# A change to a kernel

A Trainium2 kernel in raw Bass. Each change is traced through the code before it is run; then its result is given, and at the end why.

## The inputs

From the reference program:

~~~python
kernel_name = 'mk_dlrm_tower_d1_rec_r8_8e6c21'
~~~

The reference program's inputs, by name, type and shape:

~~~text
r_dense_features: float32 [2048, 128]
ids: int32 [2048, 26]
tbl_0: float32 [12500, 128]
tbl_1: float32 [1250, 128]
tbl_2: float32 [12500, 128]
tbl_3: float32 [125000, 128]
tbl_4: float32 [12500, 128]
tbl_5: float32 [12500, 128]
tbl_6: float32 [1000, 128]
tbl_7: float32 [1250, 128]
tbl_8: float32 [1250, 128]
tbl_9: float32 [1000, 128]
tbl_10: float32 [1250, 128]
tbl_11: float32 [12500, 128]
tbl_12: float32 [1250, 128]
tbl_13: float32 [12500, 128]
tbl_14: float32 [12500, 128]
tbl_15: float32 [1000, 128]
tbl_16: float32 [1000, 128]
tbl_17: float32 [1000, 128]
tbl_18: float32 [1000, 128]
tbl_19: float32 [12500, 128]
tbl_20: float32 [1000, 128]
tbl_21: float32 [1250, 128]
tbl_22: float32 [1000, 128]
tbl_23: float32 [1250, 128]
tbl_24: float32 [1250, 128]
tbl_25: float32 [1000, 128]
W_top1: float32 [607, 512]
b_top1: float32 [512]
W_top2: float32 [512, 256]
b_top2: float32 [256]
W_top3: float32 [256, 1]
~~~

## The kernel

This version passes the check below.

~~~python
from contextlib import ExitStack
import concourse.bass as bass
from concourse import mybir
F32 = mybir.dt.float32
F32R = mybir.dt.float32r
I32 = mybir.dt.int32
ALU = mybir.AluOpType
ACT = mybir.ActivationFunctionType
P = 128
LOOKED_UP = (6, 9, 15, 16, 17, 18, 20)
GATHERED = tuple(f for f in range(26) if f not in LOOKED_UP)
FEATURES = 1 + len(GATHERED) + len(LOOKED_UP)
ROWS = 1 + len(GATHERED)
LOOKUPS = len(LOOKED_UP)
PAIRS = FEATURES * (FEATURES - 1) // 2
LATER = FEATURES - 1
BANK = 512
TILES = 4
CHUNK = TILES * P
GROUP = 4
GROUPS = P // GROUP
TALL = GROUP * FEATURES
QUAD = 32
ACROSS = (GROUP - 1) * QUAD + QUAD - 4
TURN = BANK // P
TURNS = -(-ROWS // TURN)
UNIT = 8
UNITS = GROUPS // UNIT
COLS_TURNS = -(-LATER // TURN)
K_PAIRS = 3
PK = PAIRS // K_PAIRS
K1 = 1 + K_PAIRS
K_ROWS = 8
HOTS = LOOKUPS * K_ROWS
H1_SLOTS = 2
HOT_SLOTS = 4
ID_SLOTS = 2
RING = 3
BLOCKS = {
    ("unit", 2, 0): 4, ("unit", 2, 1): 4, ("unit", 2, 2): 4, ("unit", 2, 3): 4,
    ("unit", 3, 0): 4, ("unit", 3, 1): 4, ("unit", 3, 2): 4, ("unit", 3, 3): 4,
    ("columns", 6): 4, ("pairs", 2): 4,
    ("layer1", 0): 4, ("layer1", 1): 4, ("layer1", 2): 4, ("layer1", 3): 4,
}
FIRST_HOTS = ("unit", 1, 2)
LATE = 4
assert sum(BLOCKS.values()) == HOTS and sum(n for step, n in BLOCKS.items() if step[0] == "unit") == LATE * K_ROWS
STEPS = ([("unit", t, u) for t in range(TILES) for u in range(UNITS)] + [("columns", g) for g in range(COLS_TURNS)]
         + [("pairs", k) for k in range(K_PAIRS)] + [("layer1", n) for n in range(4)])
LAYER2_AFTER = ((), (0,), (), (1, 2))
DMA = 16
SPREAD = 112
def offset(row):
    return row * FEATURES - row * (row + 1) // 2
def turn_range(g):
    return g * TURN, min((g + 1) * TURN, ROWS)
def turns_before(u, awaited):
    if awaited and u >= UNITS - 1:
        return range(TURNS - 1, TURNS - 1 + (u == UNITS))
    return range(-(-u * TURNS // UNITS), min(-(-(u + 1) * TURNS // UNITS), TURNS))
def blocks_before(step):
    return sum(BLOCKS.get(before, 0) for before in STEPS[:STEPS.index(step)])
def blocks_after(*step):
    return range(blocks_before(step), blocks_before(step) + BLOCKS.get(step, 0))
def hots_after(*step):
    ahead = [min(n + HOT_SLOTS, HOTS) for n in (blocks_before(step), blocks_before(step) + BLOCKS.get(step, 0))]
    if STEPS.index(step) <= STEPS.index(FIRST_HOTS):
        return range(ahead[1] if step == FIRST_HOTS else 0)
    return range(ahead[0], ahead[1])
def dlrm_tower(nc, dense, ids, ids_t, tables, w1, b1, w2, b2, w3, out):
    B, D = dense.shape
    H1, H2 = w1.shape[1], w2.shape[1]
    N1, N2 = H1 // P, H2 // P
    chunks = B // CHUNK
    RK = tables[LOOKED_UP[0]].shape[0] // K_ROWS
    assert D == P and PK * K_PAIRS == PAIRS and B % CHUNK == 0
    assert all(tables[f].shape[0] == RK * K_ROWS for f in LOOKED_UP) and K_ROWS % HOT_SLOTS == 0
    first_pair, dense_again = D, D + PAIRS
    ALL_TURNS, ALL_UNITS = TILES * TURNS, TILES * UNITS
    COLS_STEPS = (-(-COLS_TURNS // 2), COLS_TURNS // 2)
    with ExitStack() as ctx:
        def sb(name, shape, dt=F32):
            return ctx.enter_context(nc.sbuf_tensor(name, shape, dt))
        def sem(name):
            return ctx.enter_context(nc.semaphore(name))
        ident = sb("ident", [P, P])
        w1_hi = sb("w1_hi", [P, K1, H1], F32R)
        w1_lo = sb("w1_lo", [P, K1, H1], F32R)
        w2_hi = sb("w2_hi", [P, N1, H2], F32R)
        w2_lo = sb("w2_lo", [P, N1, H2], F32R)
        w3_sb = sb("w3_sb", [P, N2])
        b1_sb = sb("b1_sb", [P, N1])
        b2_sb = sb("b2_sb", [P, N2])
        table_hi = sb("table_hi", [RK, LOOKUPS, K_ROWS, D], F32R)
        table_lo = sb("table_lo", [RK, LOOKUPS, K_ROWS, D], F32R)
        row_number = sb("row_number", [RK, K_ROWS])
        row_number_int = sb("row_number_int", [RK, K_ROWS], I32)
        index = sb("index", [P, chunks * TILES, 26], I32)
        rows = sb("rows", [P, RING, ROWS, D])
        turned = sb("turned", [P, 2, GROUPS, TALL])
        table_ids = sb("table_ids", [P, ID_SLOTS, CHUNK], I32)
        one_hot = sb("one_hot", [RK, HOT_SLOTS, CHUNK], F32R)
        looked_up = sb("looked_up", [P, LOOKUPS, CHUNK])
        input_hi = sb("input_hi", [P, K1, CHUNK], F32R)
        input_lo = sb("input_lo", [P, K1, CHUNK], F32R)
        gram = sb("gram", [P, TILES * GROUPS, LATER])
        h1_hi = sb("h1_hi", [P, H1_SLOTS, CHUNK], F32R)
        h1_lo = sb("h1_lo", [P, H1_SLOTS, CHUNK], F32R)
        h2 = sb("h2", [P, N2, CHUNK])
        pairs = turned[:, (TILES - 1) % 2].rearrange("p i f -> p (i f)")[:, 0:GROUP * PAIRS].rearrange("p (q f) -> p q f", q=GROUP)
        h1_whole = gram[:].rearrange("p a f -> p (a f)")[:, 0:N1 * CHUNK].rearrange("p (n b) -> p n b", n=N1)
        y = h2[0:1, 0, :]
        raw = [room[0:RK, n * K_ROWS * D:(n + 1) * K_ROWS * D]
               for room in (turned[:].rearrange("p a i f -> p (a i f)"), h2[:].rearrange("p n b -> p (n b)"))
               for n in range(room.shape[1] // (K_ROWS * D))][0:LOOKUPS]
        w1_raw = gram[:].rearrange("p a f -> p (a f)")[:, 0:(K1 + 1) * H1].rearrange("p (k n) -> p k n", k=K1 + 1)
        w2_raw = looked_up[:, LOOKUPS - 2:LOOKUPS].rearrange("p s b -> p (s b)")
        assert N1 * H2 == 2 * CHUNK
        turn_bank = [ctx.enter_context(nc.psum_tensor(f"turn_bank{i}", [P, TURN, P], F32)) for i in range(2)]
        gram_bank = [ctx.enter_context(nc.psum_tensor(f"gram_bank{i}", [P, BANK], F32)) for i in range(2)]
        spare_bank = [ctx.enter_context(nc.psum_tensor(f"spare_bank{i}", [P, BANK], F32)) for i in range(2)]
        late_bank = [ctx.enter_context(nc.psum_tensor(f"late_bank{i}", [P, BANK], F32)) for i in range(2)]
        ident_made = sem("ident_made")
        numbers_made = sem("numbers_made")
        numbers_ready = sem("numbers_ready")
        weights_loaded = sem("weights_loaded")
        table_loaded = [sem(f"table_loaded{s}") for s in range(LOOKUPS)]
        table_rest_loaded = [sem(f"table_rest_loaded{s}") for s in range(LOOKUPS)]
        hi_made = sem("hi_made")
        lo_made = sem("lo_made")
        w1_merged = sem("w1_merged")
        w1_hi_made = sem("w1_hi_made")
        w1_lo_made = sem("w1_lo_made")
        w2_hi_made = sem("w2_hi_made")
        w2_lo_made = sem("w2_lo_made")
        index_loaded = [sem(f"index_loaded{i}") for i in range(2)]
        dense_loaded = [sem(f"dense_loaded{i}") for i in range(RING)]
        ids_loaded = [sem(f"ids_loaded{s}") for s in range(LOOKUPS)]
        gathered = [[sem(f"gathered{i}_{g}") for g in range(TURNS)] for i in range(RING)]
        one_hot_made = sem("one_hot_made")
        one_hot_used = sem("one_hot_used")
        found_copied = sem("found_copied")
        found_placed = sem("found_placed")
        rows_turned = sem("rows_turned")
        rows_copied = sem("rows_copied")
        gram_done = sem("gram_done")
        gaps_cleared = sem("gaps_cleared")
        gram_copied = [sem(f"gram_copied{i}") for i in range(2)]
        cols_turned = sem("cols_turned")
        cols_copied = [sem(f"cols_copied{i}") for i in range(2)]
        pairs_turned = sem("pairs_turned")
        pairs_hi_made = sem("pairs_hi_made")
        pairs_split = sem("pairs_split")
        dense_hi_made = sem("dense_hi_made")
        dense_split = sem("dense_split")
        h1_summed = sem("h1_summed")
        h1_made = sem("h1_made")
        h1_hi_made = sem("h1_hi_made")
        h1_split = sem("h1_split")
        h1_used = sem("h1_used")
        h2_summed = sem("h2_summed")
        h2_made = sem("h2_made")
        y_summed = sem("y_summed")
        y_copied = sem("y_copied")
        stored = sem("stored")
        w1_rows = w1[first_pair:first_pair + PAIRS, :].rearrange("(k p) n -> p k n", p=PK)
        weight_loads = [
            (w1_raw[:, 0, :], w1[0:D, :]),
            (w1_raw[0:PK, 1:K1, :], w1_rows),
            (w1_raw[:, K1, :], w1[dense_again:dense_again + D, :]),
            (w2_raw.rearrange("p (k n) -> p k n", k=N1), w2.rearrange("(k p) n -> p k n", p=P)),
            (w3_sb[:], w3),
            (b1_sb[:], b1),
            (b2_sb[:], b2),
        ]
        index_tiles = ids.rearrange("(n p) f -> p n f", p=P)
        dense_tiles = dense.rearrange("(n p) d -> n p d", p=P)
        free_bank = [bank[:] for bank in (*gram_bank, *spare_bank)]
        whole_turn_bank = [turn_bank[i][:].rearrange("p f b -> p (f b)") for i in range(2)]
        cols_bank = [*whole_turn_bank, *free_bank, whole_turn_bank[0]]
        pairs_bank = free_bank[0:K_PAIRS]
        h1_bank = [late_bank[n % 2][:] for n in range(N1)]
        h2_bank = [free_bank[K_PAIRS], free_bank[0]]
        y_bank = late_bank[0][0:1, :]
        assert len(cols_bank) == COLS_TURNS and len(h2_bank) == N2 and len(LAYER2_AFTER) == N1
        def copy_products(engine, c, n):
            mine = int(engine is nc.scalar)
            copy = nc.scalar.copy if mine else nc.vector.tensor_copy
            engine.wait_ge(gram_done, c * ALL_UNITS + n + 1)
            of = gram_bank[mine][0:ACROSS, 0:UNIT * LATER].rearrange("p (k f) -> p k f", k=UNIT)
            copy(gram[0:ACROSS, n * UNIT:(n + 1) * UNIT, :], of).then_inc(gram_copied[mine], 1)
        def copy_cols(engine, c, g):
            copy = nc.scalar.copy if g % 2 else nc.vector.tensor_copy
            if g < 2:
                engine.wait_ge(dense_split, (c + 2) * TILES)
            engine.wait_ge(cols_turned, c * COLS_TURNS + g + 1)
            for i in range(g * TURN, min((g + 1) * TURN, LATER)):
                of = cols_bank[g][:, i % TURN * P:(i % TURN + 1) * P].rearrange("p (q f) -> p q f", q=GROUP)
                last = copy(pairs[:, :, offset(i):offset(i + 1)], of[:, :, i + 1:FEATURES])
            last.then_inc(cols_copied[g % 2], 1)
        def found_bank(s):
            return late_bank[s % 2][:] if s < LATE else whole_turn_bank[(s + 1) % 2]
        def height(k):
            return P if k == 0 else PK
        block = ctx.enter_context(nc.Block())
        @block.sync
        def _(sp):
            def load_dense(c, t):
                n = c * TILES + t
                if n >= RING:
                    sp.wait_ge(rows_turned, (n - RING) * TURNS + 1)
                sp.dma_start(rows[:, n % RING, 0, :], dense_tiles[n]).then_inc(dense_loaded[n % RING], DMA)
            def load_ids(c, s):
                lookup = c * LOOKUPS + s
                if lookup >= ID_SLOTS:
                    sp.wait_ge(one_hot_made, (lookup - ID_SLOTS + 1) * K_ROWS)
                sp.dma_start(table_ids[:, lookup % ID_SLOTS, :],
                             ids_t[LOOKED_UP[s], c * CHUNK:(c + 1) * CHUNK].partition_broadcast(P)).then_inc(ids_loaded[s], DMA)
            def load_table(s):
                of = tables[LOOKED_UP[s]].rearrange("(p k) d -> p (k d)", k=K_ROWS)
                sp.dma_start(raw[s][0:SPREAD], of[0:SPREAD]).then_inc(table_loaded[s], DMA)
                sp.dma_start(raw[s][SPREAD:RK], of[SPREAD:RK]).then_inc(table_rest_loaded[s], DMA)
            def store(c):
                sp.wait_ge(y_copied, c + 2)
                sp.dma_start(out[c * CHUNK:(c + 1) * CHUNK, :].rearrange("b n -> n b"), y).then_inc(stored, DMA)
            sp.dma_start(index[:, 0:1, :], index_tiles[:, 0:1, :]).then_inc(index_loaded[0], DMA)
            load_ids(0, 0)
            load_table(0)
            load_dense(0, 0)
            sp.dma_start(index[:, 1:, :], index_tiles[:, 1:, :]).then_inc(index_loaded[1], DMA)
            load_table(1)
            load_ids(0, 1)
            for s in range(2, LOOKUPS):
                load_table(s)
            load_dense(0, 1)
            load_ids(0, ID_SLOTS)
            for to, of in weight_loads:
                sp.dma_start(to, of).then_inc(weights_loaded, DMA)
            load_dense(0, 2)
            for s in range(ID_SLOTS + 1, LOOKUPS):
                load_ids(0, s)
            load_dense(0, 3)
            for c in range(1, chunks):
                for s in range(ID_SLOTS):
                    load_ids(c, s)
                load_dense(c, 0)
                load_dense(c, 1)
                load_ids(c, ID_SLOTS)
                load_dense(c, 2)
                for s in range(ID_SLOTS + 1, LOOKUPS):
                    load_ids(c, s)
                load_dense(c, 3)
                store(c - 1)
            store(chunks - 1)
            sp.wait_ge(stored, (chunks + 1) * DMA)
        @block.gpsimd
        def _(pool):
            pool.memset(ident[:], 0.0).then_inc(ident_made, 1)
            pool.iota(row_number_int[:], pattern=[[1, K_ROWS]], base=0, channel_multiplier=K_ROWS).then_inc(numbers_made, 1)
            pool.wait_ge(ident_made, 1)
            pool.affine_select(out=ident[:], in_=ident[:], compare_op=ALU.not_equal, fill=1.0, base=0,
                               pattern=[[-1, P]], channel_multiplier=1).then_inc(ident_made, 1)
            for t in range(chunks * TILES):
                if t < 2:
                    pool.wait_ge(index_loaded[t], DMA)
                for n, f in enumerate(GATHERED):
                    if t >= RING and (n == 0 or (n + 1) % TURN == 0):
                        pool.wait_ge(rows_turned, (t - RING) * TURNS + (n + 1) // TURN + 1)
                    pool.indirect_dma_start(
                        out=rows[:, t % RING, n + 1, :], out_offset=None, in_=tables[f],
                        in_offset=bass.IndirectOffsetOnAxis(ap=index[:, t, f:f + 1], axis=0),
                    ).then_inc(gathered[t % RING][(n + 1) // TURN], DMA)
        @block.tensor
        def _(pe):
            def look_up(c, blocks):
                for n in blocks:
                    s, k = divmod(n, K_ROWS)
                    if k == 0 and s >= LATE:
                        pe.wait_ge(rows_copied, (c + 1) * ALL_TURNS)
                    if k == 0 and s >= 2:
                        pe.wait_ge(found_copied, (c + 1) * LOOKUPS + s - 1)
                    pe.wait_ge(one_hot_made, c * HOTS + n + 1)
                    hot = one_hot[:, n % HOT_SLOTS, :]
                    bank = found_bank(s)
                    pe.matmul(bank, table_hi[:, s, k, :], hot, start=k == 0, stop=False)
                    pe.matmul(bank, table_lo[:, s, k, :], hot, start=False, stop=k == K_ROWS - 1).then_inc(one_hot_used, 1)
            def turn_rows(c, t, turns):
                i, times = (c * TILES + t) % RING, (c * TILES + t) // RING + 1
                for g in turns:
                    n = t * TURNS + g
                    f0, f1 = turn_range(g)
                    if g == 0:
                        pe.wait_ge(dense_loaded[i], times * DMA)
                        pe.wait_ge(found_copied, (c + 2) * LOOKUPS)
                    pe.wait_ge(gathered[i][g], times * DMA * (f1 - f0 - (g == 0)))
                    pe.wait_ge(rows_copied, (c + 1) * ALL_TURNS + n - 1)
                    for f in range(f0, f1):
                        last = pe.transpose(turn_bank[n % 2][:, f - f0, :], rows[:, i, f, :], ident[:])
                    last.then_inc(rows_turned, 1)
            def products(c, t, u):
                if u == 0:
                    pe.wait_ge(rows_copied, (c + 1) * ALL_TURNS + (t + 1) * TURNS)
                    pe.wait_ge(found_placed, (c + 1) * TILES + t + 1)
                n = t * UNITS + u
                pe.wait_ge(gram_copied[n % 2], (c + 1) * (ALL_UNITS // 2) + n // 2)
                for k in range(UNIT):
                    for q in range(GROUP):
                        sample = turned[:, t % 2, u * UNIT + k, q * FEATURES:(q + 1) * FEATURES]
                        last = pe.matmul(gram_bank[n % 2][q * QUAD:q * QUAD + FEATURES, k * LATER:(k + 1) * LATER],
                                         sample, sample[:, 0:LATER], start=True, stop=True)
                last.then_inc(gram_done, 1)
            def turn_products(c, g):
                if g == 0:
                    for i in range(2):
                        pe.wait_ge(gram_copied[i], (c + 2) * (ALL_UNITS // 2))
                if g == COLS_TURNS - 1:
                    pe.wait_ge(cols_copied[0], c * COLS_STEPS[0] + 1)
                for i in range(g * TURN, min((g + 1) * TURN, LATER)):
                    last = pe.transpose(cols_bank[g][:, i % TURN * P:i % TURN * P + ACROSS], gram[0:ACROSS, :, i],
                                        ident[0:ACROSS, 0:ACROSS])
                last.then_inc(cols_turned, 1)
            def turn_pairs(c, k):
                if k == 0:
                    for i in range(2):
                        pe.wait_ge(cols_copied[i], (c + 1) * COLS_STEPS[i])
                to = pairs_bank[k][0:PK, :].rearrange("p (t q i) -> p q t i", q=GROUP, i=GROUPS)
                for q in range(GROUP):
                    last = pe.transpose(to[:, q], pairs[:, q, k * PK:(k + 1) * PK], ident[:])
                last.then_inc(pairs_turned, 1)
            def add_layer1(c, n, k):
                p, cols = height(k), slice(n * P, (n + 1) * P)
                for w, x in ((w1_hi, input_hi), (w1_hi, input_lo), (w1_lo, input_hi)):
                    last = pe.matmul(h1_bank[n], w[0:p, k, cols], x[0:p, k, :],
                                     start=k == 0 and x is input_hi and w is w1_hi, stop=k == K1 - 1 and w is w1_lo)
                return last
            def dense_ahead(c, n, more):
                if n == 0:
                    pe.wait_ge(dense_split, (c + 2) * TILES)
                    pe.wait_ge(y_copied, c + 1)
                if more:
                    pe.wait_ge(found_copied, (c + 2) * LOOKUPS + LATE - 1 + n)
                add_layer1(c, n, 0)
            def layer1(c, n):
                if n >= 2:
                    pe.wait_ge(h1_made, (c + 1) * N1 + n - 1)
                for k in range(int(n < 2), K1):
                    if n == 0:
                        pe.wait_ge(pairs_split, c * K_PAIRS + k)
                    last = add_layer1(c, n, k)
                last.then_inc(h1_summed, 1)
            def layer2(c, k):
                pe.wait_ge(h1_split, c * N1 + k + 1)
                for n in range(N2):
                    for w, x in ((w2_hi, h1_hi), (w2_hi, h1_lo), (w2_lo, h1_hi)):
                        last = pe.matmul(h2_bank[n], w[:, k, n * P:(n + 1) * P], x[:, k % H1_SLOTS, :],
                                         start=k == 0 and x is h1_hi and w is w2_hi, stop=k == N1 - 1 and w is w2_lo)
                    if k == N1 - 1:
                        last.then_inc(h2_summed, 1)
                    elif n == N2 - 1:
                        last.then_inc(h1_used, 1)
            def layer3(c):
                for k in range(N2):
                    pe.wait_ge(h2_made, (c + 1) * N2 + k + 1)
                    last = pe.matmul(y_bank, w3_sb[:, k:k + 1], h2[:, k, :], start=k == 0, stop=k == N2 - 1)
                last.then_inc(y_summed, 1)
            def work_off(c, more):
                for t in range(TILES):
                    awaited = not more and t == TILES - 2
                    for u in range(UNITS):
                        if t + 1 < TILES:
                            turn_rows(c, t + 1, turns_before(u, awaited))
                        products(c, t, u)
                        if more:
                            if blocks_before(("unit", t, u)) == 0:
                                pe.wait_ge(y_copied, c + 1)
                            look_up(c + 1, blocks_after("unit", t, u))
                    if awaited:
                        turn_rows(c, t + 1, turns_before(UNITS, awaited))
                dense_ahead(c, 0, more)
                for g in range(COLS_TURNS):
                    turn_products(c, g)
                    if more:
                        if g == COLS_TURNS - 1:
                            pe.wait_ge(cols_copied[1], c * COLS_STEPS[1] + 1)
                        look_up(c + 1, blocks_after("columns", g))
                for k in range(K_PAIRS):
                    turn_pairs(c, k)
                    if more:
                        look_up(c + 1, blocks_after("pairs", k))
                dense_ahead(c, 1, more)
                for n in range(N1):
                    layer1(c, n)
                    if more:
                        look_up(c + 1, blocks_after("layer1", n))
                    for k in LAYER2_AFTER[n]:
                        layer2(c, k)
                if more:
                    turn_rows(c + 1, 0, range(0, 2))
                layer2(c, N1 - 1)
                if more:
                    turn_rows(c + 1, 0, range(2, TURNS))
                layer3(c)
            for s in range(LOOKUPS):
                pe.wait_ge(lo_made, s + 1)
                look_up(0, range(s * K_ROWS, (s + 1) * K_ROWS))
            pe.wait_ge(ident_made, 2)
            pe.wait_ge(gaps_cleared, 2)
            turn_rows(0, 0, range(TURNS))
            pe.wait_ge(weights_loaded, len(weight_loads) * DMA)
            pe.wait_ge(w1_lo_made, K1)
            pe.wait_ge(w2_lo_made, 1)
            for c in range(chunks - 1):
                work_off(c, True)
            work_off(chunks - 1, False)
        @block.scalar
        def _(act):
            def copy_found(c, blocks):
                for n in blocks:
                    s = n // K_ROWS
                    if n == 0:
                        act.wait_ge(found_placed, (c + 1) * TILES)
                    if n % K_ROWS == K_ROWS - 1:
                        act.wait_ge(one_hot_used, (c + 1) * HOTS + n + 1)
                        bank = found_bank(s)
                        nc.scalar.copy(looked_up[:, s, :], bank).then_inc(found_copied, 1)
            def copy_rows(c, t, turns):
                for g in turns:
                    n = t * TURNS + g
                    if g == 0:
                        act.wait_ge(dense_split, (c + 1) * TILES + t - 1)
                    act.wait_ge(rows_turned, c * ALL_TURNS + n + 1)
                    f0, f1 = turn_range(g)
                    to = turned[:, t % 2].rearrange("p i (q f) -> p f q i", q=GROUP)
                    of = turn_bank[n % 2][:, 0:f1 - f0, :].rearrange("p f (q i) -> p f q i", q=GROUP)
                    nc.scalar.copy(to[:, f0:f1], of).then_inc(rows_copied, 1)
            def copy_pairs(c, k):
                act.wait_ge(pairs_turned, c * K_PAIRS + k + 1)
                nc.scalar.copy(input_hi[0:PK, 1 + k, :], pairs_bank[k][0:PK, :]).then_inc(pairs_hi_made, 1)
            def relu1(c, n):
                act.wait_ge(h1_summed, c * N1 + n + 1)
                nc.scalar.activation(h1_whole[:, n, :], h1_bank[n], ACT.Relu,
                                     bias=b1_sb[:, n:n + 1]).then_inc(h1_made, 1)
            def relu2(c, n):
                if n == 0:
                    act.wait_ge(stored, (c + 1) * DMA)
                act.wait_ge(h2_summed, c * N2 + n + 1)
                nc.scalar.activation(h2[:, n, :], h2_bank[n], ACT.Relu,
                                     bias=b2_sb[:, n:n + 1]).then_inc(h2_made, 1)
            def copy_output(c):
                act.wait_ge(y_summed, c + 1)
                nc.scalar.copy(y, y_bank).then_inc(y_copied, 1)
            def work_off(c, more):
                for t in range(TILES):
                    awaited = not more and t == TILES - 2
                    for u in range(UNITS):
                        if t + 1 < TILES:
                            copy_rows(c, t + 1, turns_before(u, awaited))
                        if u % 2:
                            copy_products(act, c, t * UNITS + u)
                        if more:
                            copy_found(c + 1, blocks_after("unit", t, u))
                    if awaited:
                        copy_rows(c, t + 1, turns_before(UNITS, awaited))
                for g in range(COLS_TURNS):
                    if g % 2:
                        copy_cols(act, c, g)
                    if more:
                        copy_found(c + 1, blocks_after("columns", g))
                for k in range(K_PAIRS):
                    copy_pairs(c, k)
                    if more:
                        copy_found(c + 1, blocks_after("pairs", k))
                for n in range(N1):
                    relu1(c, n)
                    if more:
                        copy_found(c + 1, blocks_after("layer1", n))
                if more:
                    copy_rows(c + 1, 0, range(0, 2))
                for n in range(N2):
                    relu2(c, n)
                if more:
                    copy_rows(c + 1, 0, range(2, TURNS))
                copy_output(c)
            act.sem_inc(rows_copied, ALL_TURNS)
            act.sem_inc(found_copied, LOOKUPS)
            act.sem_inc(found_placed, TILES)
            act.sem_inc(gram_copied[1], ALL_UNITS // 2)
            act.sem_inc(h1_made, N1)
            act.sem_inc(h2_made, N2)
            act.sem_inc(y_copied, 1)
            act.sem_inc(stored, DMA)
            for s in range(LOOKUPS):
                act.wait_ge(table_loaded[s], DMA)
                act.wait_ge(table_rest_loaded[s], DMA)
                nc.scalar.copy(table_hi[:, s].rearrange("p k d -> p (k d)"), raw[s]).then_inc(hi_made, 1)
            for s in range(LOOKUPS):
                if s == LOOKUPS - 2:
                    act.wait_ge(w2_lo_made, 1)
                copy_found(0, range(s * K_ROWS, (s + 1) * K_ROWS))
                if s == LOOKUPS - 3:
                    act.wait_ge(w1_merged, 1)
                    nc.scalar.copy(w2_hi[:].rearrange("p k n -> p (k n)"), w2_raw).then_inc(w2_hi_made, 1)
                    for k in range(K1):
                        nc.scalar.copy(w1_hi[0:height(k), k], w1_raw[0:height(k), k]).then_inc(w1_hi_made, 1)
            act.wait_ge(lo_made, LOOKUPS)
            act.wait_ge(w1_lo_made, K1)
            copy_rows(0, 0, range(TURNS))
            for c in range(chunks - 1):
                work_off(c, True)
            work_off(chunks - 1, False)
        @block.vector
        def _(dve):
            def one_hots(c, blocks):
                for n in blocks:
                    s, k = divmod(n, K_ROWS)
                    if k == 0:
                        dve.wait_ge(ids_loaded[s], (c + 1) * DMA)
                    dve.wait_ge(one_hot_used, (c + 1) * HOTS + n - HOT_SLOTS + 1)
                    nc.vector.tensor_tensor(one_hot[:, n % HOT_SLOTS, :], table_ids[0:RK, (c * LOOKUPS + s) % ID_SLOTS, :],
                                            row_number[:, k:k + 1].broadcast_to([RK, CHUNK]), ALU.is_equal).then_inc(one_hot_made, 1)
            def copy(to, of):
                return nc.vector.tensor_tensor(to, of, of, ALU.max)
            def place_found(c, t):
                dve.wait_ge(found_copied, (c + 2) * LOOKUPS)
                if t >= 2:
                    dve.wait_ge(gram_done, c * ALL_UNITS + (t - 1) * UNITS)
                to = turned[:, t % 2].rearrange("p i (q f) -> p f q i", q=GROUP)[:, ROWS:FEATURES]
                of = looked_up[:, :, t * P:(t + 1) * P].rearrange("p s (q i) -> p s q i", q=GROUP)
                copy(to, of).then_inc(found_placed, 1)
            def split_dense(c, t):
                samples = slice(t * P, (t + 1) * P)
                dense_t = turned[:, t % 2].rearrange("p i (q f) -> p f q i", q=GROUP)[:, 0]
                hi, lo = (part[:, 0, samples].rearrange("p (q i) -> p q i", q=GROUP) for part in (input_hi, input_lo))
                copy(hi, dense_t).then_inc(dense_hi_made, 1)
                dve.wait_ge(dense_hi_made, c * TILES + t + 1)
                nc.vector.tensor_tensor(lo, dense_t, hi.bitcast(F32), ALU.subtract).then_inc(dense_split, 1)
            def split_pairs(c, k):
                dve.wait_ge(pairs_hi_made, c * K_PAIRS + k + 1)
                nc.vector.tensor_tensor(input_lo[0:PK, 1 + k, :], pairs_bank[k][0:PK, :],
                                        input_hi[0:PK, 1 + k, :].bitcast(F32), ALU.subtract).then_inc(pairs_split, 1)
            def split_h1(c, n, more):
                if n >= H1_SLOTS:
                    dve.wait_ge(h1_used, c * (N1 - 1) + n - H1_SLOTS + 1)
                dve.wait_ge(h1_made, (c + 1) * N1 + n + 1)
                of_whole = copy if more else nc.vector.tensor_copy
                of_whole(h1_hi[:, n % H1_SLOTS, :], h1_whole[:, n, :]).then_inc(h1_hi_made, 1)
                dve.wait_ge(h1_hi_made, c * N1 + n + 1)
                nc.vector.tensor_tensor(h1_lo[:, n % H1_SLOTS, :], h1_whole[:, n, :],
                                        h1_hi[:, n % H1_SLOTS, :].bitcast(F32), ALU.subtract).then_inc(h1_split, 1)
            def work_off(c, more):
                place_found(c, 0)
                place_found(c, 1)
                for t in range(TILES):
                    for u in range(UNITS):
                        if u % 2 == 0:
                            copy_products(dve, c, t * UNITS + u)
                        if u == 0 and 0 < t < TILES - 1:
                            place_found(c, t + 1)
                        if u + 1 == UNITS:
                            split_dense(c, t)
                        if more:
                            one_hots(c + 1, hots_after("unit", t, u))
                for g in range(COLS_TURNS):
                    if g % 2 == 0:
                        copy_cols(dve, c, g)
                    if more:
                        one_hots(c + 1, hots_after("columns", g))
                for k in range(K_PAIRS):
                    split_pairs(c, k)
                    if more:
                        one_hots(c + 1, hots_after("pairs", k))
                for n in range(N1):
                    if more:
                        one_hots(c + 1, hots_after("layer1", n))
                    split_h1(c, n, more)
            dve.sem_inc(gram_copied[0], ALL_UNITS // 2)
            dve.sem_inc(one_hot_used, HOTS)
            dve.sem_inc(dense_split, TILES)
            dve.wait_ge(numbers_made, 1)
            nc.vector.tensor_copy(row_number[:], row_number_int[:]).then_inc(numbers_ready, 1)
            for i in range(2):
                nc.vector.memset(gram_bank[i][:, 0:UNIT * LATER], 0.0).then_inc(gaps_cleared, 1)
            dve.wait_ge(numbers_ready, 1)
            one_hots(0, range(HOT_SLOTS))
            for s in range(LOOKUPS):
                dve.wait_ge(hi_made, s + 1)
                nc.vector.tensor_tensor(table_lo[:, s].rearrange("p k d -> p (k d)"), raw[s],
                                        table_hi[:, s].rearrange("p k d -> p (k d)").bitcast(F32), ALU.subtract).then_inc(lo_made, 1)
                one_hots(0, range(max(HOT_SLOTS, s * K_ROWS), (s + 1) * K_ROWS))
                if s == LOOKUPS - 3:
                    dve.wait_ge(weights_loaded, len(weight_loads) * DMA)
                    nc.vector.tensor_tensor(w1_raw[:, 0], w1_raw[:, 0], w1_raw[:, K1], ALU.add).then_inc(w1_merged, 1)
                if s == LOOKUPS - 1:
                    dve.wait_ge(w2_hi_made, 1)
                    nc.vector.tensor_tensor(w2_lo[:].rearrange("p k n -> p (k n)"), w2_raw,
                                            w2_hi[:].rearrange("p k n -> p (k n)").bitcast(F32), ALU.subtract).then_inc(w2_lo_made, 1)
                    for k in range(K1):
                        dve.wait_ge(w1_hi_made, k + 1)
                        nc.vector.tensor_tensor(w1_lo[0:height(k), k], w1_raw[0:height(k), k],
                                                w1_hi[0:height(k), k].bitcast(F32), ALU.subtract).then_inc(w1_lo_made, 1)
            dve.wait_ge(w1_lo_made, K1)
            dve.wait_ge(lo_made, LOOKUPS)
            for c in range(chunks - 1):
                work_off(c, True)
            work_off(chunks - 1, False)
_TABLES = [f"tbl_{i}" for i in range(26)]
_INS = ["r_dense_features", "ids", *_TABLES, "W_top1", "b_top1", "W_top2", "b_top2", "W_top3"]
_BY_PARTITION = ("b_top1", "b_top2", "W_top3")
def _rows_by_slot(d):
    at = {}
    for a in range(FEATURES):
        for b in range(a + 1, FEATURES):
            at[a, b] = d + len(at)
    table = [0] + [1 + f for f in GATHERED + LOOKED_UP]
    order = [at[tuple(sorted((table[a], table[b])))] for a in range(FEATURES) for b in range(a + 1, FEATURES)]
    return list(range(d)) + order + list(range(d + PAIRS, d + PAIRS + d))
def kernel(**inputs):
    import numpy as _np
    import concourse.bacc as _bacc
    from concourse import mybir as _mybir
    from concourse.bass_utils import run_bass_kernel_spmd as _run
    nc = _bacc.Bacc("TRN2", target_bir_lowering=False, num_devices=1, dynamic_dma_scratch_size=8192)
    given = {name: _np.asarray(inputs[name]) for name in _INS}
    for name in _BY_PARTITION:
        given[name] = given[name].reshape(-1, P).T
    given["W_top1"] = given["W_top1"][_rows_by_slot(given["r_dense_features"].shape[1])]
    given["ids_by_table"] = given["ids"].T
    arrays, args = {}, {}
    for name, a in given.items():
        a = _np.ascontiguousarray(a)
        arrays[f"in_{name}_dram"] = a
        args[name] = nc.dram_tensor(f"in_{name}_dram", a.shape, _mybir.dt.from_np(a.dtype), kind="ExternalInput").ap()
    shape = (given["r_dense_features"].shape[0], 1)
    out = nc.dram_tensor("out_0_dram", shape, F32, kind="ExternalOutput").ap()
    dlrm_tower(nc, args["r_dense_features"], args["ids"], args["ids_by_table"], [args[n] for n in _TABLES],
               args["W_top1"], args["b_top1"], args["W_top2"], args["b_top2"], args["W_top3"], out)
    r = _run(nc, [arrays], core_ids=[0])
    return r.results[0]["out_0_dram"]
~~~

## The check

Each version is built for the chip and then run in the instruction-level simulator with its race detector on. The run must end, and the outputs must be finite and agree with the reference within bounds. A version can fail by a data race, a semaphore race, a deadlock, NaN or inf, wrong values, a read of memory that it has not written, or a refusal by the build. The simulator fills memory that was never written with NaN and refuses most reads of bytes that still belong to an earlier tile. The race detector takes semaphore waits and drains, with what follows from them, as order. Queue order serves between TensorE's matmuls and transposes, except in the row-tile case below; on another engine it does not order a compute instruction's write after an earlier compute instruction's read, whatever the distance. It also counts as data races, when nothing orders them, two engines on one PSUM bank and 32-partition quadrant, reads included; two matmuls from different row tiles of one tiling mode into one bank and quadrant; and two Pool instructions in which different Q7 cores both read or both write the same 16 partitions, the cores being counted from each operand's start partition. A wait on an engine's compute instruction covers its earlier compute instructions. Most reads of SBUF or PSUM bytes last written under another tensor's name are refused, padding included.

## Change 1, to the kernel above

~~~diff
--- before.py
+++ after.py
@@ -93,7 +93,6 @@
         b2_sb = sb("b2_sb", [P, N2])
         table_hi = sb("table_hi", [RK, LOOKUPS, K_ROWS, D], F32R)
         table_lo = sb("table_lo", [RK, LOOKUPS, K_ROWS, D], F32R)
-        row_number = sb("row_number", [RK, K_ROWS])
         row_number_int = sb("row_number_int", [RK, K_ROWS], I32)
         index = sb("index", [P, chunks * TILES, 26], I32)
         rows = sb("rows", [P, RING, ROWS, D])
@@ -108,7 +107,6 @@
         h1_lo = sb("h1_lo", [P, H1_SLOTS, CHUNK], F32R)
         h2 = sb("h2", [P, N2, CHUNK])
         pairs = turned[:, (TILES - 1) % 2].rearrange("p i f -> p (i f)")[:, 0:GROUP * PAIRS].rearrange("p (q f) -> p q f", q=GROUP)
-        h1_whole = gram[:].rearrange("p a f -> p (a f)")[:, 0:N1 * CHUNK].rearrange("p (n b) -> p n b", n=N1)
         y = h2[0:1, 0, :]
         raw = [room[0:RK, n * K_ROWS * D:(n + 1) * K_ROWS * D]
                for room in (turned[:].rearrange("p a i f -> p (a i f)"), h2[:].rearrange("p n b -> p (n b)"))
@@ -118,7 +116,8 @@
         assert N1 * H2 == 2 * CHUNK
         turn_bank = [ctx.enter_context(nc.psum_tensor(f"turn_bank{i}", [P, TURN, P], F32)) for i in range(2)]
         gram_bank = [ctx.enter_context(nc.psum_tensor(f"gram_bank{i}", [P, BANK], F32)) for i in range(2)]
-        spare_bank = [ctx.enter_context(nc.psum_tensor(f"spare_bank{i}", [P, BANK], F32)) for i in range(2)]
+        spare_bank = ctx.enter_context(nc.psum_tensor("spare_bank", [P, BANK], F32))
+        row_number = ctx.enter_context(nc.psum_tensor("row_number", [P, BANK], F32))
         late_bank = [ctx.enter_context(nc.psum_tensor(f"late_bank{i}", [P, BANK], F32)) for i in range(2)]
         ident_made = sem("ident_made")
         numbers_made = sem("numbers_made")
@@ -175,12 +174,12 @@
         ]
         index_tiles = ids.rearrange("(n p) f -> p n f", p=P)
         dense_tiles = dense.rearrange("(n p) d -> n p d", p=P)
-        free_bank = [bank[:] for bank in (*gram_bank, *spare_bank)]
+        free_bank = [bank[:] for bank in (*gram_bank, spare_bank)]
         whole_turn_bank = [turn_bank[i][:].rearrange("p f b -> p (f b)") for i in range(2)]
-        cols_bank = [*whole_turn_bank, *free_bank, whole_turn_bank[0]]
-        pairs_bank = free_bank[0:K_PAIRS]
+        cols_bank = [*whole_turn_bank, *free_bank, whole_turn_bank[0], free_bank[0]]
+        pairs_bank = free_bank
         h1_bank = [late_bank[n % 2][:] for n in range(N1)]
-        h2_bank = [free_bank[K_PAIRS], free_bank[0]]
+        h2_bank = [free_bank[2], free_bank[0]]
         y_bank = late_bank[0][0:1, :]
         assert len(cols_bank) == COLS_TURNS and len(h2_bank) == N2 and len(LAYER2_AFTER) == N1
         def copy_products(engine, c, n):
@@ -313,8 +312,8 @@
                 if g == 0:
                     for i in range(2):
                         pe.wait_ge(gram_copied[i], (c + 2) * (ALL_UNITS // 2))
-                if g == COLS_TURNS - 1:
-                    pe.wait_ge(cols_copied[0], c * COLS_STEPS[0] + 1)
+                if g >= COLS_TURNS - 2:
+                    pe.wait_ge(cols_copied[0], c * COLS_STEPS[0] + g - (COLS_TURNS - 2) + 1)
                 for i in range(g * TURN, min((g + 1) * TURN, LATER)):
                     last = pe.transpose(cols_bank[g][:, i % TURN * P:i % TURN * P + ACROSS], gram[0:ACROSS, :, i],
                                         ident[0:ACROSS, 0:ACROSS])
@@ -342,7 +341,7 @@
                 add_layer1(c, n, 0)
             def layer1(c, n):
                 if n >= 2:
-                    pe.wait_ge(h1_made, (c + 1) * N1 + n - 1)
+                    pe.wait_ge(h1_split, c * N1 + n - 1)
                 for k in range(int(n < 2), K1):
                     if n == 0:
                         pe.wait_ge(pairs_split, c * K_PAIRS + k)
@@ -417,12 +416,19 @@
             def copy_found(c, blocks):
                 for n in blocks:
                     s = n // K_ROWS
-                    if n == 0:
+                    if n == K_ROWS - 1:
                         act.wait_ge(found_placed, (c + 1) * TILES)
                     if n % K_ROWS == K_ROWS - 1:
                         act.wait_ge(one_hot_used, (c + 1) * HOTS + n + 1)
                         bank = found_bank(s)
                         nc.scalar.copy(looked_up[:, s, :], bank).then_inc(found_copied, 1)
+            def place_found(c, t):
+                act.wait_ge(found_copied, (c + 2) * LOOKUPS)
+                if t >= 2:
+                    act.wait_ge(gram_done, c * ALL_UNITS + (t - 1) * UNITS)
+                to = turned[:, t % 2].rearrange("p i (q f) -> p f q i", q=GROUP)[:, ROWS:FEATURES]
+                of = looked_up[:, :, t * P:(t + 1) * P].rearrange("p s (q i) -> p s q i", q=GROUP)
+                nc.scalar.copy(to, of).then_inc(found_placed, 1)
             def copy_rows(c, t, turns):
                 for g in turns:
                     n = t * TURNS + g
@@ -437,9 +443,11 @@
                 act.wait_ge(pairs_turned, c * K_PAIRS + k + 1)
                 nc.scalar.copy(input_hi[0:PK, 1 + k, :], pairs_bank[k][0:PK, :]).then_inc(pairs_hi_made, 1)
             def relu1(c, n):
+                if n >= H1_SLOTS:
+                    act.wait_ge(h1_used, c * (N1 - 1) + n - H1_SLOTS + 1)
                 act.wait_ge(h1_summed, c * N1 + n + 1)
-                nc.scalar.activation(h1_whole[:, n, :], h1_bank[n], ACT.Relu,
-                                     bias=b1_sb[:, n:n + 1]).then_inc(h1_made, 1)
+                for to, made in ((h1_hi[:, n % H1_SLOTS, :], h1_hi_made), (h1_bank[n], h1_made)):
+                    nc.scalar.activation(to, h1_bank[n], ACT.Relu, bias=b1_sb[:, n:n + 1]).then_inc(made, 1)
             def relu2(c, n):
                 if n == 0:
                     act.wait_ge(stored, (c + 1) * DMA)
@@ -457,6 +465,8 @@
                             copy_rows(c, t + 1, turns_before(u, awaited))
                         if u % 2:
                             copy_products(act, c, t * UNITS + u)
+                        if u == 1 and t + 1 < TILES:
+                            place_found(c, t + 1)
                         if more:
                             copy_found(c + 1, blocks_after("unit", t, u))
                     if awaited:
@@ -476,6 +486,7 @@
                         copy_found(c + 1, blocks_after("layer1", n))
                 if more:
                     copy_rows(c + 1, 0, range(0, 2))
+                    place_found(c + 1, 0)
                 for n in range(N2):
                     relu2(c, n)
                 if more:
@@ -485,7 +496,6 @@
             act.sem_inc(found_copied, LOOKUPS)
             act.sem_inc(found_placed, TILES)
             act.sem_inc(gram_copied[1], ALL_UNITS // 2)
-            act.sem_inc(h1_made, N1)
             act.sem_inc(h2_made, N2)
             act.sem_inc(y_copied, 1)
             act.sem_inc(stored, DMA)
@@ -505,6 +515,7 @@
             act.wait_ge(lo_made, LOOKUPS)
             act.wait_ge(w1_lo_made, K1)
             copy_rows(0, 0, range(TURNS))
+            place_found(0, 0)
             for c in range(chunks - 1):
                 work_off(c, True)
             work_off(chunks - 1, False)
@@ -517,16 +528,9 @@
                         dve.wait_ge(ids_loaded[s], (c + 1) * DMA)
                     dve.wait_ge(one_hot_used, (c + 1) * HOTS + n - HOT_SLOTS + 1)
                     nc.vector.tensor_tensor(one_hot[:, n % HOT_SLOTS, :], table_ids[0:RK, (c * LOOKUPS + s) % ID_SLOTS, :],
-                                            row_number[:, k:k + 1].broadcast_to([RK, CHUNK]), ALU.is_equal).then_inc(one_hot_made, 1)
+                                            row_number[0:RK, k:k + 1].broadcast_to([RK, CHUNK]), ALU.is_equal).then_inc(one_hot_made, 1)
             def copy(to, of):
                 return nc.vector.tensor_tensor(to, of, of, ALU.max)
-            def place_found(c, t):
-                dve.wait_ge(found_copied, (c + 2) * LOOKUPS)
-                if t >= 2:
-                    dve.wait_ge(gram_done, c * ALL_UNITS + (t - 1) * UNITS)
-                to = turned[:, t % 2].rearrange("p i (q f) -> p f q i", q=GROUP)[:, ROWS:FEATURES]
-                of = looked_up[:, :, t * P:(t + 1) * P].rearrange("p s (q i) -> p s q i", q=GROUP)
-                copy(to, of).then_inc(found_placed, 1)
             def split_dense(c, t):
                 samples = slice(t * P, (t + 1) * P)
                 dense_t = turned[:, t % 2].rearrange("p i (q f) -> p f q i", q=GROUP)[:, 0]
@@ -538,24 +542,16 @@
                 dve.wait_ge(pairs_hi_made, c * K_PAIRS + k + 1)
                 nc.vector.tensor_tensor(input_lo[0:PK, 1 + k, :], pairs_bank[k][0:PK, :],
                                         input_hi[0:PK, 1 + k, :].bitcast(F32), ALU.subtract).then_inc(pairs_split, 1)
-            def split_h1(c, n, more):
-                if n >= H1_SLOTS:
-                    dve.wait_ge(h1_used, c * (N1 - 1) + n - H1_SLOTS + 1)
-                dve.wait_ge(h1_made, (c + 1) * N1 + n + 1)
-                of_whole = copy if more else nc.vector.tensor_copy
-                of_whole(h1_hi[:, n % H1_SLOTS, :], h1_whole[:, n, :]).then_inc(h1_hi_made, 1)
+            def split_h1(c, n):
                 dve.wait_ge(h1_hi_made, c * N1 + n + 1)
-                nc.vector.tensor_tensor(h1_lo[:, n % H1_SLOTS, :], h1_whole[:, n, :],
+                dve.wait_ge(h1_made, c * N1 + n + 1)
+                nc.vector.tensor_tensor(h1_lo[:, n % H1_SLOTS, :], h1_bank[n],
                                         h1_hi[:, n % H1_SLOTS, :].bitcast(F32), ALU.subtract).then_inc(h1_split, 1)
             def work_off(c, more):
-                place_found(c, 0)
-                place_found(c, 1)
                 for t in range(TILES):
                     for u in range(UNITS):
                         if u % 2 == 0:
                             copy_products(dve, c, t * UNITS + u)
-                        if u == 0 and 0 < t < TILES - 1:
-                            place_found(c, t + 1)
                         if u + 1 == UNITS:
                             split_dense(c, t)
                         if more:
@@ -572,12 +568,12 @@
                 for n in range(N1):
                     if more:
                         one_hots(c + 1, hots_after("layer1", n))
-                    split_h1(c, n, more)
+                    split_h1(c, n)
             dve.sem_inc(gram_copied[0], ALL_UNITS // 2)
             dve.sem_inc(one_hot_used, HOTS)
             dve.sem_inc(dense_split, TILES)
             dve.wait_ge(numbers_made, 1)
-            nc.vector.tensor_copy(row_number[:], row_number_int[:]).then_inc(numbers_ready, 1)
+            nc.vector.tensor_copy(row_number[0:RK, 0:K_ROWS], row_number_int[:]).then_inc(numbers_ready, 1)
             for i in range(2):
                 nc.vector.memset(gram_bank[i][:, 0:UNIT * LATER], 0.0).then_inc(gaps_cleared, 1)
             dve.wait_ge(numbers_ready, 1)
~~~

### Trace

**Step 1. Hunks in order.**
- `row_number` leaves SBUF and `h1_whole` (a view of `gram`) goes.
- PSUM: `spare_bank` becomes one bank, and `row_number` takes a bank of its own.
- `free_bank` has three entries, `cols_bank` reuses `turn_bank[0]` at g=5 and `gram_bank[0]` at g=6, and `h2_bank[0]` becomes the spare bank.
- `turn_products` waits on `cols_copied[0]` at g=5 and g=6.
- `layer1` waits on `h1_split` instead of `h1_made`.
- `copy_found` waits on `found_placed` at n=7 instead of n=0; `place_found` moves to ScalarE.
- `relu1` issues two activations, into `h1_hi` and into `h1_bank[n]`, and takes the `h1_used` wait.
- The initial increment of `h1_made` is gone; `place_found(0, 0)` is added in setup.
- VectorE: `one_hots` reads `row_number` from PSUM, `split_h1` makes only the low part from `h1_bank[n]`, and its `place_found` calls go.

**Step 2. PSUM space and the `row_number` operands.** Tensors: turn 2, gram 2, spare 1, row_number 1, late 2, in all 8 of 2 KiB each, which is the eight banks. `tensor_copy(row_number[0:RK, 0:K_ROWS], ...)` writes 4-byte elements, so the narrow-write trouble is absent. `one_hots` has one PSUM input and one SBUF input; the Trainium skill's PSUM page allows VectorE one PSUM tensor input. The first read follows `dve.wait_ge(numbers_ready, 1)`. Only VectorE touches the bank, so no bank conflict arises.

**Step 3. `cols_bank` reuse.** COLS_TURNS is 7, the list is tb0, tb1, g0, g1, spare, tb0, g0, and its length is 7. At g=5 the wait is `c*4 + 5 - 5 + 1`, that is c*4+1, which is the copy of g=0 out of tb0. At g=6 it is c*4+2, the copy of g=2 out of g0. VectorE makes the copies of g=0, 2, 4, 6 in order, so the counts name the right copies. Lookup s=4 (`columns` 6) uses tb1, guarded by `cols_copied[1]` at c*3+1. Lookup s=5 uses tb0 from `layer1` 0, after `turn_pairs` has awaited all of `cols_copied`. Closed.

**Step 4. Pairs and h2 banks.** Does `layer2(c, 0)` overwrite the spare bank while `pairs_bank[2]` is still read? `layer1(c, 0)` waits `pairs_split` for k=1..3, so up to c*3+3, and that split follows the copy through `pairs_hi_made`. Both readers are done. In the next chunk `products` waits for `rows_copied` through turn 4, issued on ScalarE after both `relu2` reads of h2; g0 is free by then.

**Step 5. `place_found` on ScalarE, counts.** `found_placed` starts at 4. `place_found(0, 0)` gives 5, and `products(0, 0, 0)` needs 5. Tile 1 is placed at t=0, u=1 and gives 6; `products(0, 1, 0)` needs 6. Tile 3 is placed at t=2, u=1 and gives 8. `copy_found(1, ...)` reaches n=7 in `("unit", 2, 1)`, after that placing in the same loop trip, and waits for 8. A wait at n=0 would have come in u=0, before it. No deadlock. The last chunk has no lookups and places the same tiles.

**Step 6. `place_found` memory.** `looked_up` is complete: the wait is `found_copied >= (c + 2) * LOOKUPS`, 14 for c=0. For t=2 `gram_done >= c*16 + 4` covers the readers of tile 0 in `turned[:, 0]`. For t=1 of a later chunk, `pairs` shares `turned[:, 1]`; ScalarE has waited `pairs_turned` in `copy_pairs`, and those transposes came after every `cols_copied`. For t=0 of chunk c+1 the earlier `copy_products` with n=15 awaited `gram_done` c*16+16. In setup, `lo_made` ends the `raw` reads. Overwriting `looked_up` in the next chunk comes after ScalarE's own wait on `found_placed` at n=7. The output is 4-D, like that of `copy_rows`.

**Step 7. h1 slots and waits across engines.** `relu1(c, 2)` waits `h1_used` c*3+1, from `layer2(c, 0)`, issued after `layer1(c, 1)`. `relu1(c, 3)` waits c*3+2, from `layer2(c, 1)`, issued after `layer1(c, 3)`, which itself needs only `h1_split` c*4+2. No cycle. `split_h1(c, n)` waits both `h1_hi_made` and `h1_made`, c*4+n+1, so VectorE reads the bank after both ScalarE instructions. `h1_lo` slots follow through `h1_used`. For n=0 and 1 of a new chunk ScalarE has awaited `h2_summed` in `relu2`, behind all `layer2` reads. `layer1(c, 2)` overwrites late bank 0 only after split 0. `layer3` into that bank follows `h1_split` of n=2. Closed.

**Step 8. The two activations inside `relu1`.** The loop expands to:
- first: `activation(h1_hi[:, n % 2, :], h1_bank[n], Relu, ...)`, inc `h1_hi_made`;
- second: `activation(h1_bank[n], h1_bank[n], Relu, ...)`, inc `h1_made`.

Is the second one's write of `h1_bank[n]` ordered after the first one's read of it? For c=0, n=0 the bank is `late_bank0`, 128 partitions by 512 fp32, and both instructions cover all of it. Before the first stands `act.wait_ge(h1_summed, 1)`. Between the two there is no line: ScalarE never waits on `h1_hi_made`, whose only waiter is VectorE's `split_h1`, and no other engine's signal to ScalarE intervenes. The only order is ScalarE's queue. The check states that queue order on an engine other than TensorE does not order a write after an earlier read, whatever the distance. The bytes are identical, so the pair is an unordered read and write, and it happens for every n on every chunk. The Trainium skill calls the ScalarE queue strict FIFO and says back-to-back ACTIVATEs overlap by about 93 ns, which is issue order and not a completion wait.

The second activation's own in-place read and write are one instruction at identical elements and are not at issue. Contrast the same hazard elsewhere on ScalarE: `copy_found` awaits `found_placed`, its own engine's semaphore, before overwriting `looked_up`. In `relu1` such a line is missing.

**Step 9. Values.** If order held, the values would be right: `h1_hi` is the rounded relu, the bank holds the full relu, and `split_h1` subtracts. The PSUM bits do not matter, because the next first matmul of the bank has `start=True`.

**Step 10. Forecast.** Banks, counts, slots and shapes close. One fault stands and is met on every schedule, first at chunk 0, n=0: the in-place activation writes `h1_bank[0]` with nothing ordering it after the previous activation's read. The forecast is a data race reported on late_bank0.

Verdict before the run: it fails with a data race (chance of passing: 8 in 100).

### Result

The version passed the check. It also gave the right result on a Trainium2 chip.

## Why change 1 passed

A near version deadlocked:

~~~text
DeadlockException: Deadlock detected!
simulate(): machine quiescent with 49 timeline(s) still parked — deadlock:
  core 0 I-107: parked on SemWait { wait: SyncWait { sync_type: semaphore, id: 152, ant_name: Some("one_hot_made"), wait_mode: sem_ge_imm, wait_value: Some(80), wait_reg: None }, receive_overhead_ns: 0 }
  core 0 I-1882: parked on SemWait { wait: SyncWait { sync_type: semaphore, id: 157, ant_name: Some("rows_copied"), wait_mode: sem_ge_imm, wait_value: Some(38), wait_reg: None }, receive_overhead_ns: 29 }
[cut]
~~~

From that version to this one:

~~~diff
--- before.py
+++ after.py
@@ -417,5 +417,5 @@
                 for n in blocks:
                     s = n // K_ROWS
-                    if n == 0:
+                    if n == K_ROWS - 1:
                         act.wait_ge(found_placed, (c + 1) * TILES)
                     if n % K_ROWS == K_ROWS - 1:
~~~

The easiest place to break was the move of `place_found` to ScalarE, because `copy_found` on the same engine waits for the semaphore that `place_found` increments. `found_placed` starts at 4, and tiles 0, 1 and 2 of chunk 0 bring it to 7. The eighth increment comes from `place_found(c, t + 1)` at t=2, u=1. For chunk 1 `act.wait_ge(found_placed, (c + 1) * TILES)` asks for 8.

`BLOCKS` gives four blocks to each of `("unit", 2, 0)` and `("unit", 2, 1)`, so n=0 falls at u=0 and n=7 at u=1, after the placing in that trip. `if n == K_ROWS - 1:` therefore waits once the increment is issued. It still precedes the first write to `looked_up`, which also happens at n=7.

With `if n == 0:` ScalarE waits at t=2, u=0 for its own later instruction. The message fits: `rows_copied` 38 equals 20 + n - 1 with n=19, the last turn of tile 3. That turn needs `copy_rows` of g=2, which ScalarE issues at u=1. `one_hot_made` 80 is likely the queue of `load_ids` at lookup 11, stalled downstream. The rule is from the code: an engine cannot pass a wait that only its own later instruction meets.

The two ScalarE activations on `h1_bank[n]` drew no report; no message says why.

The trace in hindsight. Step 8 went wrong. It quoted the loop over `((h1_hi[:, n % H1_SLOTS, :], h1_hi_made), (h1_bank[n], h1_made))` and took the check's sentence on a write after an earlier read as certain to report this pair. The result contradicts that: the pair runs for every n and no race was reported, and the chip run was right.

The printed check text read literally does support the step, so that text and the result disagree. Nothing printed names the exemption; one for a later instruction that rereads and overwrites the same elements in place is only likely. Step 10 carried the fault into the forecast, and its data race on `late_bank0` was not reported; its "on every schedule" was firmer than the text could bear.

Step 5 held. It found that n=7 comes in `("unit", 2, 1)` after the placing and that "A wait at n=0 would have come in u=0", which is the near version's deadlock. Its counts of 5, 6 and 8 recount correctly, as do the bank and split counts of steps 3 and 7.

To carry over. When a producer moves to the engine that also waits on its semaphore, run that engine's loop by hand and check that each wait comes after the increment it needs. A literal reading of the race rule predicted a report for an in-place ScalarE rewrite of a bank that the previous activation read, and none came.
